# A change to a kernel

A Trainium2 kernel in raw Bass. Each change is traced through the code before it is run; then its result is given, and at the end why.

## The inputs

The reference program's inputs, by name, type and shape:

~~~text
L0_attn_x: float32 [8, 512, 128]
L0_attn_wq: float32 [16, 128, 8]
L0_attn_bq: float32 [16, 1, 8]
L0_attn_wk: float32 [16, 128, 8]
L0_attn_bk: float32 [16, 1, 8]
L0_attn_wv: float32 [16, 128, 8]
L0_attn_bv: float32 [16, 1, 8]
L0_attn_wo: float32 [128, 128]
L0_attn_bo: float32 [128]
L0_ffn_gate_w: float32 [8, 128]
L0_ffn_w1: float32 [8, 128, 512]
L0_ffn_w2: float32 [8, 512, 128]
L0_c: float32 [8, 128]
L0_wmod: float32 [128, 768]
L1_attn_Wq: float32 [128, 128]
L1_attn_bq: float32 [128]
L1_attn_Wd: float32 [128, 32]
L1_attn_bd: float32 [32]
L1_attn_Wu: float32 [32, 256]
L1_attn_bu: float32 [256]
L1_attn_Wo: float32 [128, 128]
L1_attn_bo: float32 [128]
L1_ffn_W1: float32 [8, 128, 512]
L1_ffn_b1: float32 [8, 512]
L1_ffn_W2: float32 [8, 512, 128]
L1_ffn_b2: float32 [8, 128]
L1_ffn_gate_W: float32 [128, 8]
L1_ffn_shared_W: float32 [128, 128]
L1_ffn_shared_b: float32 [128]
L1_ffn_gamma: float32 [128]
L1_ffn_beta: float32 [128]
L1_c: float32 [8, 128]
L1_wmod: float32 [128, 768]
~~~

## The kernel

This version passes the check below. Parts that the changes do not touch are left out, as marked.

~~~python
from contextlib import ExitStack
import concourse.bass as bass
from concourse import mybir
F32 = mybir.dt.float32
BF16 = mybir.dt.bfloat16
F32R = mybir.dt.float32r
ALU = mybir.AluOpType
ACT = mybir.ActivationFunctionType
AX = mybir.AxisListType
P = 128
B, T, D = 8, 512, 128
NT = T // P
H, HD = 16, 8
HG = 4
NG = H // HG
E, F = 8, 512
NF = F // P
KSEL = 2 * T // E
ROUNDS = KSEL // 8
EARLY = (B - 1) * E
EPS = 1e-5
UNITS = H * NT
PARTS = 3
TERMS = PARTS * PARTS
STACK = TERMS * HD
MROW = STACK
R = 32
RING = 16
SBANKS, TBANKS = 3, 2
QSLOTS = 5
SHIFT_A, SCALE_A, GATE_A, SHIFT_B, SCALE_B, GATE_B = range(6)
class Batch:
    def __init__(self, own, before=True, here=True, after=True):
        self.own, self.before, self.here, self.after = own, before, here, after
def as_bf16(bank):
    return bank[:].bitcast(BF16)
def window(tensor, offset, dims):
    return bass.AP(tensor=tensor, offset=offset, ap=dims)
def units_back(u, banks):
    return banks if u >= banks else UNITS + u - max(w for w in range(UNITS) if w % banks == u)
def settle(eng):
    eng.nop(nofuse=True)
def norm(nc, half, xin, mv, rstd, step, bb, out, ready):
    pool = nc.gpsimd
    def over_features(ap):
        return ap.unsqueeze(2).to_broadcast([P, NT, D])
# ... lines 47 to 67 left out
def scores_of(u, it):
    j = u // (HG * NT)
    if j < NG // 2:
        return it.own, j + NG // 2, it.here
    return it.own + 1, j - NG // 2, it.after
def program_attention(nc, io, keep, scratch, held):
    ctx = ExitStack()
    with ctx:
        def sb(name, shape, dt=F32):
            return ctx.enter_context(nc.sbuf_tensor(name, shape, dt))
        def pb(name, shape, dt=F32):
            return ctx.enter_context(nc.psum_tensor(name, shape, dt))
        def sem(name):
            held.append(nc.alloc_semaphore(name=name))
            return held[-1]
        x_all, probs_tok, pos_tok, mod, scale1, ident = (
            keep["x"], keep["probs"], keep["pos"], keep["mod"], keep["scale1"], keep["ident"])
# ... lines 85 to 93 left out
        gates = sb("gates", [P, 2, B, D])
        cT = sb("cT", [P, 2, B])
        siluT = sb("siluT", [P, 2, B])
        sig = sb("sig", [P, 2, B])
# ... lines 98 to 103 left out
        grow = sb("grow", [B, 7, D])
        ident_b = sb("ident_b", [P, P], BF16)
        ones = sb("ones", [48, T], BF16)
        half = sb("half", [P, NT])
        q_stack = [sb(f"q_stack{i}", [P, H, T], BF16) for i in range(2)]
        k_stack = [sb(f"k_stack{i}", [P, H, T], BF16) for i in range(2)]
        v_ext = [sb(f"v_ext{i}", [P, NT, H, 32]) for i in range(2)]
        probs = sb("p_ring", [P, RING, T])
        hT = sb("hT", [P, T])
        xh1 = sb("xh1", [P, NT, D])
        xh2 = sb("xh2", [P, NT, D])
        st1 = sb("st1", [P, NT, 6])
        mv1 = sb("mv1", [P, NT, 2])
        st2 = sb("st2", [P, NT, 6])
        mv2 = sb("mv2", [P, NT, 2])
        rstd1 = sb("rstd1", [P, 3, NT])
        rstd2 = sb("rstd2", [P, 3, NT])
        q_parts = sb("q_parts", [P, PARTS, T], BF16)
        k_parts = sb("k_parts", [P, PARTS, T], BF16)
        q_rest = sb("q_rest", [P, T])
        k_rest = sb("k_rest", [P, T])
        nmax = sb("nmax", [P, NG, HG * NT])
        m_rest = sb("m_rest", [P, HG * NT])
        m_parts = sb("m_parts", [P, NG, PARTS * HG * NT], BF16)
        m_rows = sb("m_rows", [PARTS * HG * NT, NG, P], BF16)
        att = sb("att", [P, 2, T])
        rec = sb("rec", [P, NG, NT, HG])
        att_tok = sb("att_tok", [P, NT, D])
        attT = sb("attT", [P, T])
        wo_gated = sb("wo_gated", [P, D])
        h2T = sb("h2T", [P, T])
        lg_max = sb("lg_max", [P, NT])
        lg = sb("lg", [P, NT, E])
        lg_exp = sb("lg_exp", [P, NT, E])
        lg_sum = sb("lg_sum", [P, NT])
        lg_inv = sb("lg_inv", [P, NT])
        prob_now = sb("prob_now", [P, NT, E])
        probT = sb("probT", [E, T])
        rows = [sb(f"rows{i}", [EARLY, T])[:] for i in range(2)]
        is_taken = sb("is_taken", [EARLY, T])
        rank = sb("rank", [EARLY, T])
        best = sb("best", [EARLY, 8])
        ps_s = [pb(f"ps_s{i}", [P, T]) for i in range(SBANKS)]
        ps_t = [pb(f"ps_t{i}", [P, T]) for i in range(TBANKS)]
        ps_av = pb("ps_av", [P, T])
        bank_a = pb("bank_a", [P, T])
        bank_b = pb("bank_b", [P, T])
        c_in = sem("c_in")
        wqkv_in = sem("wqkv_in")
        x0_in = sem("x0_in")
        x_in = sem("x_in")
        rest_in = sem("rest_in")
        ones_in = sem("ones_in")
        sig_e = sem("sig_e")
        silu = sem("silu")
        mod_mm = sem("mod_mm")
        mod_ready = sem("mod_ready")
        gate_mm = sem("gate_mm")
        gate_step = sem("gate_step")
        grow_ready = sem("grow_ready")
        grow_out = sem("grow_out")
        gates_in = sem("gates_in")
        consts = sem("consts")
        identb_ready = sem("identb_ready")
        st1_done = sem("st1_done")
        mv1_done = sem("mv1_done")
        r1_step = sem("r1_step")
        xh1_ready = sem("xh1_ready")
        hT_filled = sem("hT_filled")
        hT_ready = sem("hT_ready")
        q_filled = sem("q_filled")
        q1_ready = sem("q1_ready")
        q_rest_ready = sem("q_rest_ready")
        q2_ready = sem("q2_ready")
        q3_ready = sem("q3_ready")
        k_filled = sem("k_filled")
        k1_ready = sem("k1_ready")
        k_rest_ready = sem("k_rest_ready")
        k2_ready = sem("k2_ready")
        k3_ready = sem("k3_ready")
        v_filled = sem("v_filled")
        v_ready = sem("v_ready")
        q_saved = sem("q_saved")
        k_saved = sem("k_saved")
        stack_in = [sem(f"stack_in{j}") for j in range(NG)]
        s_filled = sem("s_filled")
        max_done = sem("max_done")
        t_filled = sem("t_filled")
        exp_done = sem("exp_done")
        av_done = sem("av_done")
        av_saved = sem("av_saved")
        m_step = sem("m_step")
        m_parts_ready = [sem(f"m_parts_ready{j}") for j in range(NG)]
        m_filled = [sem(f"m_filled{j}") for j in range(NG)]
        m_rows_ready = [sem(f"m_rows_ready{j}") for j in range(NG)]
        m_in = [sem(f"m_in{j}") for j in range(NG)]
        avT_filled = [sem(f"avT_filled{j}") for j in range(NG)]
        rec_done = [sem(f"rec_done{j}") for j in range(NG)]
        avT_read = [sem(f"avT_read{j}") for j in range(NG)]
        attT_filled = sem("attT_filled")
        attT_ready = sem("attT_ready")
        wog_ready = sem("wog_ready")
        xbias_ready = sem("xbias_ready")
        o_filled = sem("o_filled")
        x_ready = sem("x_ready")
        st2_done = sem("st2_done")
        mv2_done = sem("mv2_done")
        r2_step = sem("r2_step")
        xh2_ready = sem("xh2_ready")
        h2T_filled = sem("h2T_filled")
        h2T_ready = sem("h2T_ready")
        lg_filled = sem("lg_filled")
        lg_step = sem("lg_step")
        lg_ready = sem("lg_ready")
        lg_exp_ready = sem("lg_exp_ready")
        prob_inv = sem("prob_inv")
        prob_ready = sem("prob_ready")
        prob_kept = sem("prob_kept")
        pT_filled = sem("pT_filled")
        probT_ready = sem("probT_ready")
        probT_out = sem("probT_out")
        rows_in = sem("rows_in")
        best_found = sem("best_found")
        best_taken = sem("best_taken")
        rank_step = sem("rank_step")
        rank_ready = sem("rank_ready")
        pos_filled = sem("pos_filled")
        pos_ready = sem("pos_ready")
        block = ctx.enter_context(nc.Block())
        def pipeline(eng, iteration):
            iteration(Batch(-1, before=False, here=False), 1)
            iteration(Batch(0, before=False), 0)
            iteration(Batch(1), 1)
            with eng.Fori(0, (B - 4) // 2) as i:
                iteration(Batch(2 * i + 2), 0)
                iteration(Batch(2 * i + 3), 1)
            iteration(Batch(B - 2), B % 2)
            iteration(Batch(B - 1, after=False), (B - 1) % 2)
            iteration(Batch(B, here=False, after=False), B % 2)
        def tokens(ap):
            return ap.rearrange("p (t n) -> p t n", t=NT)
        @block.sync
        def _(sp):
            sp.dma_start(cT[:], io["cT"]).then_inc(c_in, 16)
            sp.dma_start(x_all[:, 0], io["x"][0].rearrange("(t p) d -> p t d", p=P)).then_inc(x0_in, 16)
            sp.dma_start(wmod[:], io["wmod"]).then_inc(c_in, 16)
            sp.dma_start(ident[:], io["ident"]).then_inc(c_in, 16)
            for tile, name in ((wq, "wq"), (wk, "wk"), (wv, "wv"), (bq, "bq"), (bk, "bk")):
                sp.dma_start(tile[:], io[name]).then_inc(wqkv_in, 16)
            sp.dma_start(bv[:], io["bv"].partition_broadcast(P)).then_inc(wqkv_in, 16)
            sp.dma_start(vectors[:], io["vectors"].partition_broadcast(B)).then_inc(rest_in, 16)
            sp.dma_start(wo[:], io["wo"]).then_inc(rest_in, 16)
            sp.dma_start(gate_w[:], io["gate_w"]).then_inc(rest_in, 16)
            sp.dma_start(x_all[:, 1:B], io["x"][1:B].rearrange("b (t p) d -> p b t d", p=P)).then_inc(x_in, 16)
            sp.wait_ge(consts, 1)
            for i in range(2):
                sp.dma_start(k_stack[i][MROW:MROW + PARTS], ones[:]).then_inc(ones_in, 16)
            def move_maxima(bb, j, par):
                sp.wait_ge(m_rows_ready[j], bb + 1)
                sp.dma_start(q_stack[par][MROW:MROW + PARTS, HG * j:HG * (j + 1), :],
                             m_rows[:, j, :]).then_inc(m_in[j], 16)
            def save_parts(parts, ready, saved, dram, slots, bb):
                for j in range(NG):
                    sp.wait_ge(stack_in[j], 32 * bb)
                    settle(sp)
                for c in range(PARTS):
                    sp.wait_ge(ready[c], bb + 1)
                    for slot in range(c, slots, PARTS):
                        sp.dma_start(dram.ap()[slot * HD:(slot + 1) * HD].rearrange("e h t -> h e t"),
                                     parts[:, c, :]).then_inc(saved, 16)
            def iteration(it, par):
                b, nxt, prev = it.own, it.own + 1, it.own - 1
                if it.here:
                    move_maxima(b, 1, par)
                if it.after:
                    save_parts(k_parts, (k1_ready, k2_ready, k3_ready), k_saved, scratch["k"], PARTS, nxt)
                    save_parts(q_parts, (q1_ready, q2_ready, q3_ready), q_saved, scratch["q"], QSLOTS, nxt)
                    if it.before:
                        sp.wait_ge(t_filled, UNITS * b)
                        settle(sp)
                    sp.wait_ge(k_saved, 16 * PARTS * (nxt + 1))
                    settle(sp)
                    sp.wait_ge(q_saved, 16 * QSLOTS * (nxt + 1))
                    settle(sp)
                    for j in range(NG):
                        n = HG * T
                        sp.dma_start(k_stack[1 - par][0:STACK, HG * j:HG * (j + 1), :],
                                     window(scratch["k"], n * j, [[0, PARTS], [H * T, PARTS * HD], [1, n]])
                                     ).then_inc(stack_in[j], 16)
                        sp.dma_start(q_stack[1 - par][0:STACK, HG * j:HG * (j + 1), :],
                                     window(scratch["q"], n * j, [[HD * H * T, PARTS], [H * T, PARTS * HD], [1, n]])
# ... lines 295 to 334 left out
                settle(pool)
                nc.gpsimd.tensor_copy(parts[:, 0, :], nmax[:, j, :]).then_inc(m_step, 1)
                pool.wait_ge(m_step, done + 1)
                nc.gpsimd.tensor_tensor(m_rest[:], nmax[:, j, :], parts[:, 0, :], ALU.subtract).then_inc(m_step, 1)
                pool.wait_ge(m_step, done + 2)
                settle(pool)
                nc.gpsimd.tensor_copy(parts[:, 1, :], m_rest[:]).then_inc(m_step, 1)
                pool.wait_ge(m_step, done + 3)
                nc.gpsimd.tensor_tensor(parts[:, 2, :], m_rest[:], parts[:, 1, :], ALU.subtract
                                        ).then_inc(m_parts_ready[j], 1)
            def iteration(it, par):
                b, nxt, prev = it.own, it.own + 1, it.own - 1
                if it.after:
                    pool.wait_ge(mv1_done, nxt + 1)
                    pool.wait_ge(hT_filled, nxt)
                    norm(nc, half, x_all[:, nxt], mv1, rstd1, r1_step, nxt, xh1, xh1_ready)
                if it.here:
                    maxima(b, 1)
                if it.after:
                    split(k_rest, k_rest_ready, k_parts, k2_ready, k3_ready, k_saved, PARTS, nxt)
                    split(q_rest, q_rest_ready, q_parts, q2_ready, q3_ready, q_saved, QSLOTS, nxt)
                if it.before:
                    pool.wait_ge(gates_in, 16)
                    pool.wait_ge(rest_in, 48)
                    pool.wait_ge(o_filled, prev)
                    nc.gpsimd.tensor_tensor(wo_gated[:], wo[:], gates[:, 0, prev, :], ALU.mult).then_inc(wog_ready, 1)
                    for t in range(NT):
                        last = nc.gpsimd.tensor_tensor(x_all[:, prev, t, :], x_all[:, prev, t, :],
                                                       gates[:, 1, prev, :], ALU.add)
                    last.then_inc(xbias_ready, 1)
                if it.here:
                    maxima(b, 2)
                if it.before:
                    pool.wait_ge(mv2_done, prev + 1)
                    pool.wait_ge(h2T_filled, prev)
                    norm(nc, half, x_all[:, prev], mv2, rstd2, r2_step, prev, xh2, xh2_ready)
                if it.here:
                    maxima(b, 3)
                if it.before:
                    pool.wait_ge(prob_ready, prev + 1)
                    settle(pool)
                    nc.gpsimd.tensor_copy(probs_tok[:, prev], prob_now[:]).then_inc(prob_kept, 1)
                if it.after:
                    maxima(nxt, 0)
            pipeline(pool, iteration)
        @block.scalar
        def _(act):
            act.wait_ge(c_in, 48)
            nc.scalar.activation(sig[:], cT[:], ACT.Exp, scale=-1.0).then_inc(sig_e, 1)
            def exponential(b, u):
                act.wait_ge(t_filled, UNITS * b + u + 1)
                if u % HG == 0 and not (isinstance(b, int) and b == 0 and u < RING):
                    act.wait_ge(av_done, H * b + (u - RING) // HG + 1)
                nc.scalar.activation(probs[:, u % RING, :], ps_t[u % TBANKS][:], ACT.Exp, scale=HD ** -0.5
                                     ).then_inc(exp_done, 1)
            def save_av(b, j):
                act.wait_ge(av_done, H * b + NT * (j + 1))
                if j >= 2:
                    act.wait_ge(avT_filled[j - 2], b + 1)
                else:
                    act.wait_ge(avT_filled[j + 2], b)
                nc.scalar.copy(att[:, j % 2, :], ps_av[:]).then_inc(av_saved, 1)
            def save_maxima(bb, j, bank):
                act.wait_ge(m_filled[j], bb + 1)
                act.wait_ge(m_in[j], 16 * bb)
                n = PARTS * HG * NT
                nc.scalar.copy(m_rows[:, j, :], as_bf16(bank)[0:n, 0:P]).then_inc(m_rows_ready[j], 1)
            def iteration(it, par):
                b, nxt, prev = it.own, it.own + 1, it.own - 1
                def shift_h():
                    act.wait_ge(hT_filled, nxt + 1)
                    act.wait_ge(v_filled, nxt)
                    act.wait_ge(mod_ready, 3)
                    nc.scalar.activation(hT[:], bank_a[:], ACT.Identity, scale=scale1[:, 0, 0, bass.ds(nxt, 1)],
                                         bias=mod[:, 0, SHIFT_A, bass.ds(nxt, 1)]).then_inc(hT_ready, 1)
                def first_part(which):
                    filled, saved, slots, parts, bank, bias, ready = {
                        "q": (q_filled, q_saved, QSLOTS, q_parts, bank_a, bq, q1_ready),
                        "k": (k_filled, k_saved, PARTS, k_parts, bank_b, bk, k1_ready)}[which]
                    act.wait_ge(filled, nxt + 1)
                    act.wait_ge(saved, 16 * slots * nxt)
                    act.wait_ge(wqkv_in, 96)
                    nc.scalar.activation(parts[:, 0, :], bank[:], ACT.Identity, bias=bias[:]).then_inc(ready, 1)
                def save_attT():
                    act.wait_ge(attT_filled, prev + 1)
                    act.wait_ge(o_filled, prev)
                    nc.scalar.copy(attT[:], bank_b[:]).then_inc(attT_ready, 1)
                def shift_h2():
                    act.wait_ge(h2T_filled, prev + 1)
                    act.wait_ge(lg_filled, prev)
                    nc.scalar.activation(h2T[:], bank_b[:], ACT.Identity, scale=scale1[:, 0, 1, bass.ds(prev, 1)],
                                         bias=mod[:, 0, SHIFT_B, bass.ds(prev, 1)]).then_inc(h2T_ready, 1)
                def exp_logits():
                    act.wait_ge(lg_ready, prev + 1)
                    act.wait_ge(prob_ready, prev)
                    nc.scalar.activation(lg_exp[:], lg[:], ACT.Exp).then_inc(lg_exp_ready, 1)
                def save_probT():
                    act.wait_ge(pT_filled, prev + 1)
                    act.wait_ge(probT_out, 16 * prev)
                    nc.scalar.copy(probT[:], bank_b[0:E, :]).then_inc(probT_ready, 1)
                work = {}
                if it.before:
                    work |= {5: lambda: save_av(prev, 3), 17: save_attT, 31: shift_h2, 37: exp_logits, 46: save_probT}
                if it.here:
                    work |= {7: lambda: save_maxima(b, 1, bank_b), 22: lambda: save_maxima(b, 2, bank_b),
                             38: lambda: save_maxima(b, 3, bank_b), 21: lambda: save_av(b, 0),
                             36: lambda: save_av(b, 1), 53: lambda: save_av(b, 2)}
                if it.after:
                    work |= {6: shift_h, 11: lambda: first_part("k"), 12: lambda: first_part("q"),
                             55: lambda: save_maxima(nxt, 0, bank_a)}
                for u in range(UNITS):
                    if it.here:
                        exponential(b, u)
                    if u in work:
                        work[u]()
            pipeline(act, iteration)
        @block.vector
        def _(dve):
            dve.wait_ge(sig_e, 1)
            nc.vector.tensor_scalar(sig[:], sig[:], 1.0, None, ALU.add).then_inc(silu, 1)
            dve.wait_ge(silu, 1)
            nc.vector.reciprocal(sig[:], sig[:]).then_inc(silu, 1)
            dve.wait_ge(silu, 2)
            nc.vector.tensor_tensor(siluT[:], cT[:], sig[:], ALU.mult).then_inc(silu, 1)
            nc.vector.tensor_copy(ident_b[:], ident[:]).then_inc(identb_ready, 1)
            def statistics(xin, st, mv, st_done, mv_done, bb):
                settle(dve)
                for t in range(NT):
                    last = nc.vector.bn_stats(st[:, t, :], xin[:, t, :])
                last.then_inc(st_done, 1)
                dve.wait_ge(st_done, bb + 1)
                settle(dve)
                for t in range(NT):
                    last = nc.vector.bn_aggr(mv[:, t, :], st[:, t, :])
                last.then_inc(mv_done, 1)
            def maximum(bs, js, v, u):
                dve.wait_ge(s_filled, UNITS * bs + HG * NT * js + v + 1)
                if v == 0:
                    dve.wait_ge(m_parts_ready[js], bs)
                n = (v % HG) * NT + v // HG
                nc.vector.tensor_reduce(nmax[:, js, n:n + 1], ps_s[u % SBANKS][:], AX.X, ALU.max, negate=True
                                        ).then_inc(max_done, 1)
            def mod_vectors():
                dve.wait_ge(mod_mm, 1)
                v = bank_b[:, 0:12 * B].rearrange("p (l c b) -> p l c b", l=2, c=6)
                nc.vector.tensor_copy(mod[:], v).then_inc(mod_ready, 1)
                nc.vector.tensor_scalar(scale1[:, :, 0, :], v[:, :, SCALE_A, :], 1.0, None, ALU.add
                                        ).then_inc(mod_ready, 1)
                nc.vector.tensor_scalar(scale1[:, :, 1, :], v[:, :, SCALE_B, :], 1.0, None, ALU.add
                                        ).then_inc(mod_ready, 1)
            def gate_rows():
                dve.wait_ge(gate_mm, 1)
                v = bank_b[0:B, :].rearrange("p (k d) -> p k d", k=4)
                nc.vector.tensor_copy(graw[:], v).then_inc(gate_step, 1)
                nc.vector.tensor_scalar(gstep[:], v, 0.0, 2.0, ALU.is_ge, ALU.mult).then_inc(gate_step, 1)
                dve.wait_ge(gate_step, 2)
                nc.vector.scalar_tensor_tensor(gabs[:], graw[:], -1.0, graw[:], ALU.mult, ALU.max).then_inc(gate_step, 1)
                nc.vector.tensor_scalar(gsign[:], gstep[:], -1.0, None, ALU.add).then_inc(gate_step, 1)
                dve.wait_ge(gate_step, 4)
                nc.vector.scalar_tensor_tensor(gclamp[:], gabs[:], 0.25, gsign[:], ALU.max, ALU.mult
                                               ).then_inc(gate_step, 1)
                dve.wait_ge(gate_step, 5)
                dve.wait_ge(rest_in, 48)
                for to, of, by in ((0, 0, None), (1, 0, 0), (2, 1, None), (3, 2, None), (4, 2, 1), (5, 3, 2), (6, 3, 3)):
                    if by is None:
                        nc.vector.tensor_copy(grow[:, to, :], gclamp[:, of, :]).then_inc(grow_ready, 1)
                    else:
                        nc.vector.tensor_tensor(grow[:, to, :], gclamp[:, of, :], vectors[:, by, :], ALU.mult
                                                ).then_inc(grow_ready, 1)
            def iteration(it, par):
                b, nxt, prev = it.own, it.own + 1, it.own - 1
                def rest(which):
# ... lines 507 to 556 left out
                    dve.wait_ge(prob_kept, prev)
                    nc.vector.tensor_tensor(prob_now[:], lg_exp[:], lg_inv[:].unsqueeze(2).to_broadcast([P, NT, E]),
                                            ALU.mult).then_inc(prob_ready, 1)
                if it.after:
                    if not it.here:
                        dve.wait_ge(x0_in, 16)
                    elif not it.before:
                        dve.wait_ge(x_in, 16)
                    dve.wait_ge(xh1_ready, nxt)
                    statistics(x_all[:, nxt], st1, mv1, st1_done, mv1_done, nxt)
                work = {}
                if it.after and not it.here:
                    work |= {0: mod_vectors, 19: gate_rows}
                if it.before:
                    work |= {9: lambda: normalise(prev, 3, bank_b), 22: residual, 35: logits, 40: router}
                if it.here:
                    work |= {26: lambda: normalise(b, 0, bank_a), 43: lambda: normalise(b, 1, bank_a),
                             59: lambda: normalise(b, 2, bank_b)}
                if it.after:
                    work |= {11: lambda: rest("k"), 13: lambda: rest("q"), 17: values}
                rounds = {}
                if it.here and not it.after:
                    rounds = {50: range(0, 2), 62: range(2, 5)}
                elif not it.here and it.before:
                    rounds = {3: range(5, 6), 15: range(6, 8), 28: range(8, 14), 37: range(14, 15),
                              50: range(15, ROUNDS)}
                for u in range(UNITS):
                    bs, js, there = scores_of(u, it)
                    if there:
                        maximum(bs, js, u % (HG * NT), u)
                    if u in work:
                        work[u]()
                    for n in rounds.get(u, ()):
                        if n == 0:
                            dve.wait_ge(rows_in, 16)
                        take_best(nc, rows, best[:], best_found, best_taken, n)
                if not it.here and it.before:
                    rank_taken(nc, rows, is_taken[:], rank[:], best_taken, rank_step, rank_ready)
                    dve.wait_ge(pos_filled, 1)
                    nc.vector.tensor_copy(
                        pos_tok[:, 0:B - 1], ps_s[0][:, 0:NT * EARLY].rearrange("p (t b e) -> p b t e", t=NT, b=B - 1)
                    ).then_inc(pos_ready, 1)
            pipeline(dve, iteration)
        @block.tensor
        def _(pe):
            def quarter(t):
                return slice(P * t, P * (t + 1))
            pe.wait_ge(c_in, 48)
            pe.wait_ge(silu, 3)
            for l in range(2):
                for c in range(6):
                    n = (6 * l + c) * B
                    last = nc.tensor.matmul(bank_b[:, n:n + B], wmod[:, l, c * D:(c + 1) * D], siluT[:, l, :],
                                            start=True, stop=True)
            last.then_inc(mod_mm, 1)
            def score(bs, js, v, u, par):
                if v == 0:
                    pe.wait_ge(stack_in[js], 32 * (bs + 1))
                done = UNITS * bs + HG * NT * js + v
                back = units_back(u, SBANKS)
                if not (isinstance(done, int) and done < back):
                    pe.wait_ge(max_done, done - back + 1)
                h, t = HG * js + v % HG, v // HG
                nc.tensor.matmul(ps_s[u % SBANKS][:], q_stack[par][0:STACK, h, quarter(t)], k_stack[par][0:STACK, h, :],
                                 start=True, stop=True).then_inc(s_filled, 1)
            def score_t(b, u, par):
                j, t, g = u // (HG * NT), u // HG % NT, u % HG
                if u % (HG * NT) == 0:
                    pe.wait_ge(m_in[j], 16 * (b + 1))
                    pe.wait_ge(ones_in, 32)
                if u >= TBANKS or not (isinstance(b, int) and b == 0):
                    pe.wait_ge(exp_done, UNITS * b + u - units_back(u, TBANKS) + 1)
                h = HG * j + g
                nc.tensor.matmul(ps_t[u % TBANKS][:], k_stack[par][0:STACK + PARTS, h, quarter(t)],
                                 q_stack[par][0:STACK + PARTS, h, :], start=True, stop=True).then_inc(t_filled, 1)
            def weigh(b, k, par):
                j, t = k // NT, k % NT
                pe.wait_ge(exp_done, UNITS * b + HG * (k + 1))
                pe.wait_ge(v_ready, b + 1)
                if t == 0:
                    pe.wait_ge(av_saved, NG * b + j)
                for g in range(HG):
                    last = nc.tensor.matmul(ps_av[32 * g:32 * (g + 1), :], v_ext[par][:, t, HG * j + g, :],
                                            probs[:, (HG * k + g) % RING, :], start=(t == 0), stop=(t == NT - 1))
                last.then_inc(av_done, 1)
            def transposes(bank, of, filled):
                for t in range(NT):
                    last = nc.tensor.transpose(bank[:, quarter(t)], of(t), ident[:])
                last.then_inc(filled, 1)
            def iteration(it, par):
                b, nxt, prev = it.own, it.own + 1, it.own - 1
                def free(*choices):
                    for there, s, n in choices:
                        if there:
                            pe.wait_ge(s, n)
                            return
                def norm_T():
                    pe.wait_ge(xh1_ready, nxt + 1)
                    free((it.here, m_rows_ready[0], b + 1))
                    transposes(bank_a, lambda t: xh1[:, t, :], hT_filled)
                def project_k():
                    pe.wait_ge(hT_ready, nxt + 1)
                    pe.wait_ge(wqkv_in, 96)
                    free((it.before, avT_read[3], prev + 1), (it.here, m_rows_ready[1], b + 1), (True, mod_ready, 3))
                    nc.tensor.matmul(bank_b[:], wk[:], hT[:], start=True, stop=True).then_inc(k_filled, 1)
                def project_q():
                    pe.wait_ge(hT_ready, nxt + 1)
                    nc.tensor.matmul(bank_a[:], wq[:], hT[:], start=True, stop=True).then_inc(q_filled, 1)
                def project_v():
                    free((True, q_rest_ready, nxt + 1))
                    for t in range(NT):
                        last = nc.tensor.matmul(bank_a[:, quarter(t)], hT[:, quarter(t)], wv[:], start=True, stop=True)
                    last.then_inc(v_filled, 1)
                def gate_products():
                    free((True, k_rest_ready, nxt + 1))
                    for k, (l, c) in enumerate(((0, GATE_A), (0, GATE_B), (1, GATE_A), (1, GATE_B))):
                        last = nc.tensor.matmul(bank_b[0:B, k * D:(k + 1) * D], siluT[:, l, :],
                                                wmod[:, l, c * D:(c + 1) * D], start=True, stop=True)
                    last.then_inc(gate_mm, 1)
                def heads_T(bb, j, bank, *choices):
                    free(*choices)
                    pe.wait_ge(av_saved, NG * bb + j + 1)
                    transposes(bank, lambda t: att[:, j % 2, quarter(t)], avT_filled[j])
# ... lines 680 to 686 left out
                def tokens_T():
                    pe.wait_ge(avT_read[3], prev + 1)
                    free((it.after, k_rest_ready, nxt + 1))
                    transposes(bank_b, lambda t: att_tok[:, t, :], attT_filled)
# ... lines 691 to 698 left out
                def norm2_T():
                    pe.wait_ge(xh2_ready, prev + 1)
                    free((it.here, m_rows_ready[2], b + 1), (True, attT_ready, prev + 1))
                    transposes(bank_b, lambda t: xh2[:, t, :], h2T_filled)
# ... lines 703 to 709 left out
                def probs_T():
                    pe.wait_ge(prob_ready, prev + 1)
                    free((it.here, m_rows_ready[3], b + 1), (True, h2T_ready, prev + 1))
                    for t in range(NT):
                        last = nc.tensor.transpose(bank_b[0:E, quarter(t)], prob_now[:, t, :], ident[:])
                    last.then_inc(pT_filled, 1)
# ... lines 716 to 757 left out
    def __init__(self, own, before=True, here=True, after=True, later=True):
        super().__init__(own, before, here, after)
        self.later = later
def program_experts(nc, io, keep, scratch, held):
    ctx = ExitStack()
    with ctx:
        def sb(name, shape, dt=F32):
            return ctx.enter_context(nc.sbuf_tensor(name, shape, dt))
        def pb(name, shape, dt=F32):
            return ctx.enter_context(nc.psum_tensor(name, shape, dt))
        def sem(name):
            held.append(nc.alloc_semaphore(name=name))
            return held[-1]
        x_all, probs_tok, pos_tok, mod, scale1, ident = (
            keep["x"], keep["probs"], keep["pos"], keep["mod"], keep["scale1"], keep["ident"])
# ... lines 773 to 900 left out
        Q = 4 * E
        SMALL = 16 * 13
        block = ctx.enter_context(nc.Block())
        def pipeline(eng, iteration):
            iteration(Stage(-2, False, False, False), 0)
            iteration(Stage(-1, False, False), 1)
            iteration(Stage(0, False), 0)
            iteration(Stage(1), 1)
            with eng.Fori(0, (B - 4) // 2) as i:
                iteration(Stage(2 * i + 2), 0)
                iteration(Stage(2 * i + 3), 1)
            iteration(Stage(B - 2, later=False), B % 2)
            iteration(Stage(B - 1, after=False, later=False), (B - 1) % 2)
            iteration(Stage(B, here=False, after=False, later=False), B % 2)
        def tokens(ap):
            return ap.rearrange("p (t n) -> p t n", t=NT)
        def quarter(t):
            return slice(P * t, P * (t + 1))
        def over_tokens(ap):
            return ap.unsqueeze(1).to_broadcast([P, NT, D])
        @block.sync
        def _(sp):
            sp.dma_start(slots[:], io["slots"].partition_broadcast(P)).then_inc(slots_in, 16)
            sp.dma_start(rows[0], scratch["probs"].ap()[B - 1]).then_inc(probs_in, 16)
            sp.dma_start(w1_0[:], io["w1_0"].rearrange("e d f -> d e f")).then_inc(w1_0_in, 16)
            sp.dma_start(w2_0[:], io["w2_0"].rearrange("e (n p) d -> p e n d", p=P)).then_inc(w2_0_in, 16)
            for tile, name in ((shared_b, "shared_b"), (lower, "lower")):
                sp.dma_start(tile[:], io[name].partition_broadcast(P)).then_inc(small_in, 16)
            for tile, name in ((block_mask, "block_mask"), (b1, "b1"), (b2, "b2"), (wq1, "wq1"), (bq1, "bq1"),
                               (wd, "wd"), (bd, "bd"), (wu, "wu"), (wo1, "wo1"), (gate1, "gate1"),
                               (shared_w, "shared_w")):
                sp.dma_start(tile[:], io[name]).then_inc(small_in, 16)
            for i in range(2):
                sp.dma_start(hid1[i][:], io["w1_1"][E // 2 * i:E // 2 * (i + 1)].rearrange("e d f -> d e f")
                             ).then_inc(w1_in, 16)
            sp.dma_start(w2_1[:], io["w2_1"].rearrange("e (n p) d -> p e n d", p=P)).then_inc(w2_in, 16)
            def gate_rows(tile, k, n, bb, loaded):
                sp.dma_start(tile, scratch["gates"].ap()[k:k + n, bass.ds(bb, 1), :].partition_broadcast(P)
                             ).then_inc(loaded, 16)
            gate_rows(gate_att1[:], 3, 2, 0, gate_att1_in)
            def iteration(it, par):
                nxt, nn, prev = it.own + 1, it.own + 2, it.own - 1
                if it.before:
                    sp.wait_ge(xb2_ready, prev)
                    sp.wait_ge(outg_ready, prev)
                    settle(sp)
                    gate_rows(gate_end[:], 5, 2, prev, gate_end_in)
                if it.later:
                    sp.wait_ge(gated0_ready, nn)
                    settle(sp)
                    gate_rows(gate0[:], 2, 1, nn, gate0_in)
                if it.after and it.later:
                    sp.wait_ge(xb1_ready, nxt + 1)
                    sp.wait_ge(wo1g_ready, nxt + 1)
                    settle(sp)
                    gate_rows(gate_att1[:], 3, 2, nxt + 1, gate_att1_in)
                if it.before:
                    sp.wait_ge(out_ready, prev + 1)
                    sp.dma_start(io["out"][prev].rearrange("(t p) d -> p t d", p=P), x_done[:]).then_inc(stored, 16)
            pipeline(sp, iteration)
            sp.wait_ge(stored, 16 * B)
        @block.gpsimd
        def _(pool):
            nc.gpsimd.memset(half[:], -0.5).then_inc(consts, 1)
            pool.wait_ge(consts, 1)
            nc.gpsimd.memset(latent[R:R + 1, :], 1.0).then_inc(consts, 1)
            pool.wait_ge(consts, 2)
            nc.gpsimd.memset(v1[:, :, D:D + 1], 1.0).then_inc(consts, 1)
            pool.wait_ge(consts, 3)
            def add_vector(bb, row, ready):
                settle(pool)
                for t in range(NT):
                    last = nc.gpsimd.tensor_tensor(x_all[:, bb, t, :], x_all[:, bb, t, :], row, ALU.add)
                last.then_inc(ready, 1)
            def norm_a(m):
                pool.wait_ge(mva_done, m + 1)
                pool.wait_ge(xha_split, m)
                norm(nc, half, x_all[:, m], mv_a, rs_a, ra_step, m, xh_a, xha_ready)
            def split_w1():
                pool.wait_ge(w1_in, 32)
                for i in range(2):
                    half_of = slice(E // 2 * i, E // 2 * (i + 1))
                    nc.gpsimd.tensor_copy(w1_high[:, half_of], hid1[i][:]).then_inc(w1_step, 1)
                    pool.wait_ge(w1_step, i + 1)
                    nc.gpsimd.tensor_tensor(w1_low[:, half_of], hid1[i][:], w1_high[:, half_of], ALU.subtract
                                            ).then_inc(w1_ready, 1)
            def iteration(it, par):
                b, nxt, nn, prev = it.own, it.own + 1, it.own + 2, it.own - 1
                if it.later and (it.here or not it.after):
                    norm_a(nn)
                if it.after:
                    pool.wait_ge(mvb_done, nxt + 1)
                    pool.wait_ge(hT1_filled, nxt)
                    norm(nc, half, x_all[:, nxt], mv_b, rs_b, rb_step, nxt, xh_b, xhb_ready)
                elif it.later:
                    norm_a(1)
                    split_w1()
                if it.after:
                    pool.wait_ge(xhb_ready, nxt + 1)
                    pool.wait_ge(gate_att1_in, 16 * (nxt + 1))
                    add_vector(nxt, gate_att1[:, 1, :], xb1_ready)
                    pool.wait_ge(o1_filled, nxt)
                    pool.wait_ge(small_in, SMALL)
                    nc.gpsimd.tensor_tensor(wo1_gated[:], wo1[:], gate_att1[:, 0, :], ALU.mult).then_inc(wo1g_ready, 1)
                if it.before:
                    pool.wait_ge(gate_end_in, 16 * (prev + 1))
                    add_vector(prev, gate_end[:, 1, :], xb2_ready)
                    pool.wait_ge(mvo_done, prev + 1)
                    pool.wait_ge(out_ready, prev)
                    norm(nc, half, acc[1 - par][:], mv_o, rs_o, ro_step, prev, xh_o, xho_ready)
                if it.after:
                    pool.wait_ge(qexp_ready, nxt + 1)
                    pool.wait_ge(qpos_ready, nxt + 1)
                    nc.gpsimd.tensor_tensor(q_exp[:], q_exp[:], q_pos[:], ALU.add).then_inc(qphi_ready, 1)
                    pool.wait_ge(mvf_done, nxt + 1)
                    pool.wait_ge(hTf_filled, nxt)
                    norm(nc, half, x_all[:, nxt], mv_f, rs_f, rf_step, nxt, xh_f, xhf_ready)
                if it.later:
                    pool.wait_ge(gated0_ready, nn + 1)
                    settle(pool)
                    nc.gpsimd.tensor_tensor(x_all[:, nn], x_all[:, nn], gated0[:], ALU.add).then_inc(x0_ready, 1)
            pipeline(pool, iteration)
# ... lines 1023 to 1040 left out
                def gelu0(e):
                    act.wait_ge(z0_filled, E * nn + e + 1)
                    if e >= 2 or not (isinstance(nn, int) and nn == 0):
                        act.wait_ge(y0_filled, E * nn + e - 1)
                    nc.scalar.activation(hid0[e % 2][:].rearrange("p n k -> p (n k)"), a0[:], ACT.Gelu
                                         ).then_inc(hid0_ready, 1)
                def save_gselT(e):
                    bank = a1 if it.here else ps_z[0]
                    act.wait_ge(t_filled, E * nn + e + 1)
                    if e >= 2 or not (isinstance(nn, int) and nn == 0):
                        act.wait_ge(sc_filled, E * nn + e - 1)
                    nc.scalar.copy(gselT[e % 2][:], bank[:]).then_inc(gselT_ready, 1)
                def shift_1():
                    act.wait_ge(hT1_filled, nxt + 1)
                    act.wait_ge(q1_filled, nxt)
                    nc.scalar.activation(hT1[:], b0_[:], ACT.Identity, scale=scale1[:, 1, 0, bass.ds(nxt, 1)],
                                         bias=mod[:, 1, SHIFT_A, bass.ds(nxt, 1)]).then_inc(hT1_ready, 1)
                def save_latent():
                    act.wait_ge(lat_filled, nxt + 1)
                    act.wait_ge(uv_filled, nxt)
                    act.wait_ge(small_in, SMALL)
                    nc.scalar.activation(latent[0:R, :], b1_[0:R, :], ACT.Identity, bias=bd[:]).then_inc(lat_ready, 1)
                def q_positive():
                    act.wait_ge(q1_filled, nxt + 1)
                    act.wait_ge(qphi_ready, nxt)
                    nc.scalar.activation(q_pos[:], b0_[:], ACT.Relu, bias=bq1[:]).then_inc(qpos_ready, 1)
                def exp_qk():
                    act.wait_ge(qmin_ready, nxt + 1)
                    nc.scalar.activation(q_exp[:], q_exp[:], ACT.Exp).then_inc(qexp_ready, 1)
                    act.wait_ge(kmin_ready, nxt + 1)
                    nc.scalar.activation(k_exp[:], k_exp[:], ACT.Exp).then_inc(kexp_ready, 1)
                def save_v1():
                    act.wait_ge(uv_filled, nxt + 1)
                    act.wait_ge(ctx_filled, nxt)
                    nc.scalar.copy(v1[:, :, 0:D], tokens(b0_[:])).then_inc(v1_ready, 1)
                def save_attT1():
                    act.wait_ge(attT1_filled, nxt + 1)
                    act.wait_ge(o1_filled, nxt)
                    nc.scalar.copy(attT1[:], b0_[:]).then_inc(attT1_ready, 1)
# ... lines 1080 to 1089 left out
                def exp_router():
                    act.wait_ge(lshift_ready, nxt + 1)
                    act.wait_ge(comb_ready, nxt)
                    nc.scalar.activation(lexp[:], lshift[:], ACT.Exp).then_inc(lexp_ready, 1)
                def gelu_shared():
                    act.wait_ge(sh_ready, nxt + 1)
                    nc.scalar.activation(sh[:], sh[:], ACT.Gelu).then_inc(shg_ready, 1)
                def save_combT():
                    act.wait_ge(combT_filled, nxt + 1)
                    act.wait_ge(b2_filled, nxt)
                    nc.scalar.copy(combT[:], b1_[0:E, :]).then_inc(combT_ready, 1)
# ... lines 1101 to 1123 left out
            def statistics(xin_, st, mv, st_done, mv_done, bb, read):
                dve.wait_ge(read, bb)
                settle(dve)
                for t in range(NT):
                    last = nc.vector.bn_stats(st[:, t, :], xin_[:, t, :])
                last.then_inc(st_done, 1)
                dve.wait_ge(st_done, bb + 1)
                settle(dve)
                for t in range(NT):
                    last = nc.vector.bn_aggr(mv[:, t, :], st[:, t, :])
                last.then_inc(mv_done, 1)
# ... lines 1135 to 1148 left out
                def finish_stats():
                    dve.wait_ge(o_added, E * b)
                    statistics(acc[1 - par], st_o, mv_o, sto_done, mvo_done, prev, xho_ready)
# ... lines 1152 to 1160 left out
                def start_b():
                    dve.wait_ge(x0_ready, nxt + 1)
                    statistics(x_all[:, nxt], st_b, mv_b, stb_done, mvb_done, nxt, xhb_ready)
# ... lines 1164 to 1171 left out
                def start_a(m):
                    statistics(x_all[:, m], st_a, mv_a, sta_done, mva_done, m, xha_ready)
                def split_a(m):
                    dve.wait_ge(xha_ready, m + 1)
                    dve.wait_ge(g_filled, 2 * m)
                    nc.vector.tensor_copy(xha_high[:], xh_a[:]).then_inc(xha_rounded, 1)
                    dve.wait_ge(xha_rounded, m + 1)
                    nc.vector.tensor_tensor(xha_low[:], xh_a[:], xha_high[:], ALU.subtract).then_inc(xha_split, 1)
                def split_f():
                    dve.wait_ge(hTf_rounded, nxt + 1)
                    nc.vector.tensor_tensor(hTf_low[1 - par][:], hT_f[:], hTf_high[1 - par][:], ALU.subtract
                                            ).then_inc(hTf_split, 1)
# ... lines 1184 to 1190 left out
                def save_y0(e):
                    dve.wait_ge(y0_filled, E * nn + e + 1)
                    if e >= 2 or not (isinstance(nn, int) and nn == 0):
                        dve.wait_ge(sc_filled, E * nn + e - 1)
                    nc.vector.tensor_copy(y0[e % 2][:], a1[:, 0:D]).then_inc(y0_ready, 1)
                def gate_0():
                    dve.wait_ge(sc_filled, E * (nn + 1))
                    dve.wait_ge(x0_ready, nn)
                    dve.wait_ge(gate0_in, 16 * (nn + 1))
                    nc.vector.tensor_tensor(gated0[:], tokens(a2[:]), over_tokens(gate0[:]), ALU.mult
                                            ).then_inc(gated0_ready, 1)
                def take_last(n):
                    if n == 0:
                        dve.wait_ge(probs_in, 16)
                    take_best(nc, rows, best[:], best_found, best_taken, n)
                def place_last():
                    dve.wait_ge(pos_filled, 1)
                    nc.vector.tensor_copy(pos_tok[:, B - 1], ps_o[:, 0:NT * E].rearrange("p (t e) -> p t e", t=NT)
                                          ).then_inc(pos_ready, 1)
                def q_negative():
                    if not it.here:
                        dve.wait_ge(small_in, SMALL)
                    dve.wait_ge(qpos_ready, nxt + 1)
                    dve.wait_ge(num_filled, nxt)
                    nc.vector.tensor_scalar(q_exp[:], b0_[:], bq1[:], 0.0, ALU.add, ALU.min).then_inc(qmin_ready, 1)
                def k_negative():
                    dve.wait_ge(uk_filled, nxt + 1)
                    dve.wait_ge(kphi_ready, nxt)
                    nc.vector.tensor_scalar(k_exp[:], b1_[:], 0.0, None, ALU.min).then_inc(kmin_ready, 1)
                def k_features():
                    dve.wait_ge(kexp_ready, nxt + 1)
                    dve.wait_ge(ctx_filled, nxt)
                    nc.vector.scalar_tensor_tensor(k_phi[:].rearrange("p t n -> p (t n)"), b1_[:], 0.0, k_exp[:],
                                                   ALU.max, ALU.add).then_inc(kphi_ready, 1)
                def mask_context():
                    dve.wait_ge(ctx_filled, nxt + 1)
                    dve.wait_ge(num_filled, nxt)
                    nc.vector.tensor_tensor(context[:, 0:P], b1_[:, 0:P], block_mask[:, 0:P], ALU.mult)
                    nc.vector.tensor_scalar(context[:, P:P + H], block_mask[:, P:P + H], b1_[:, P:P + 1], None,
                                            ALU.mult).then_inc(ctx_ready, 1)
# ... lines 1231 to 1258 left out
                    def step(n, ins):
                        ins.then_inc(top_step, 1)
                        dve.wait_ge(top_step, done + n)
                    def of(ap, axis):
                        return ap.unsqueeze(axis).to_broadcast([P, NT, E, E])
# ... lines 1264 to 1282 left out
                def shared():
                    dve.wait_ge(sh_filled, nxt + 1)
                    dve.wait_ge(acc_ready, nxt)
                    nc.vector.tensor_tensor(sh[:], tokens(b0_[:]), over_tokens(shared_b[:]), ALU.add
                                            ).then_inc(sh_ready, 1)
# ... lines 1288 to 1362 left out
            def transposes(bank, of, filled):
                for t in range(NT):
                    last = nc.tensor.transpose(bank[:, quarter(t)], of(t), ident[:])
                last.then_inc(filled, 1)
            def by_token(bank, lhs, rhs, width, filled):
                for t in range(NT):
                    last = nc.tensor.matmul(bank[:, width * t:width * (t + 1)], lhs(t), rhs, start=True, stop=True)
                last.then_inc(filled, 1)
# ... lines 1371 to 1426 left out
                def place_last():
                    pe.wait_ge(rank_ready, 1)
                    for t in range(NT):
                        last = nc.tensor.transpose(ps_o[:, E * t:E * (t + 1)], rank[:, quarter(t)], ident[0:E, 0:E])
                    last.then_inc(pos_filled, 1)
# ... lines 1432 to 1437 left out
                def latents():
                    pe.wait_ge(hT1_ready, nxt + 1)
                    pe.wait_ge(combT_ready, nxt)
                    nc.tensor.matmul(b1_[0:R, :], wd[:], hT1[:], start=True, stop=True).then_inc(lat_filled, 1)
                def queries():
                    nc.tensor.matmul(b0_[:], wq1[:], hT1[:], start=True, stop=True).then_inc(q1_filled, 1)
                def keys():
                    pe.wait_ge(lat_ready, nxt + 1)
                    by_token(b1_, lambda t: latent[:, quarter(t)], wu[:, 0:D], D, uk_filled)
                def values():
                    pe.wait_ge(qpos_ready, nxt + 1)
                    pe.wait_ge(qmin_ready, nxt + 1)
                    by_token(b0_, lambda t: latent[:, quarter(t)], wu[:, D:2 * D], D, uv_filled)
# ... lines 1451 to 1466 left out
                def att_T():
                    pe.wait_ge(att1_ready, nxt + 1)
                    transposes(b0_, lambda t: att1[:, t, :], attT1_filled)
                def project_o():
                    pe.wait_ge(attT1_ready, nxt + 1)
                    pe.wait_ge(wo1g_ready, nxt + 1)
                    by_token(b1_, lambda t: attT1[:, quarter(t)], wo1_gated[:], D, o1_filled)
                def norm2_T():
                    pe.wait_ge(xhf_ready, nxt + 1)
                    transposes(b0_, lambda t: xh_f[:, t, :], hTf_filled)
                def logits():
                    pe.wait_ge(hTf_ready, nxt + 1)
                    pe.wait_ge(x1_ready, nxt + 1)
                    by_token(b1_, lambda t: hT_f[:, quarter(t)], gate1[:], E, l_filled)
                def shared():
                    by_token(b0_, lambda t: hT_f[:, quarter(t)], shared_w[:], D, sh_filled)
                def comb_T():
                    pe.wait_ge(comb_ready, nxt + 1)
                    for t in range(NT):
                        last = nc.tensor.transpose(b1_[0:E, quarter(t)], comb[1 - par][:, t, :], ident[:])
                    last.then_inc(combT_filled, 1)
                def biases():
                    pe.wait_ge(combT_ready, nxt + 1)
                    pe.wait_ge(sh_ready, nxt + 1)
                    by_token(b0_, lambda t: combT[:, quarter(t)], b2[:], D, b2_filled)
# ... lines 1492 to 1526 left out
def build(nc, io):
    scratch = {"k": nc.dram_tensor("k_parts_dram", (PARTS * HD, H, T), BF16, kind="Internal"),
               "q": nc.dram_tensor("q_parts_dram", (QSLOTS * HD, H, T), BF16, kind="Internal"),
               "gates": nc.dram_tensor("gates_dram", (7, B, D), F32, kind="Internal"),
               "probs": nc.dram_tensor("probs_dram", (B, E, T), F32, kind="Internal")}
    with ExitStack() as ctx:
        shapes = {"x": [P, B, NT, D], "probs": [P, B, NT, E], "pos": [P, B, NT, E], "mod": [P, 2, 6, B], "scale1": [P, 2, 2, B],
                  "ident": [P, P]}
        keep = {name: ctx.enter_context(nc.sbuf_tensor(name, shape, F32)) for name, shape in shapes.items()}
        held = []
        program_attention(nc, io, keep, scratch, held)
        nc.all_engine_barrier()
        nc.clear_and_free_semaphores(held)
        nc.all_engine_barrier()
        program_experts(nc, io, keep, scratch, [])
def laid_out(v):
    import numpy as np
    eye = np.eye(P, dtype=np.float32)
    head = np.arange(P) // HD
    return {
        "x": v["L0_attn_x"],
        "cT": np.stack([v["L0_c"].T, v["L1_c"].T], 1),
        "wmod": np.stack([v["L0_wmod"], v["L1_wmod"]], 1),
        "ident": eye,
# ... lines 1551 to 1580 left out
def kernel(**inputs):
# ... lines 1582 to 1587 left out
    io = {name[3:]: nc.dram_tensor(name, a.shape, mybir.dt.from_np(a.dtype), kind="ExternalInput").ap()
          for name, a in arrays.items()}
    io["out"] = nc.dram_tensor("out_x", (B, T, D), F32, kind="ExternalOutput").ap()
    build(nc, io)
    result = run_bass_kernel_spmd(nc, [arrays], core_ids=[0])
    return result.results[0]["out_x"]
~~~

## The check

Each version is built for the chip and then run in the instruction-level simulator with its race detector on. The run must end, and the outputs must be finite and agree with the reference within bounds. A version can fail by a data race, a semaphore race, a deadlock, NaN or inf, wrong values, a read of memory that it has not written, or a refusal by the build. The simulator fills memory that was never written with NaN and refuses most reads of bytes that still belong to an earlier tile.

## Change 1, to the kernel above

~~~diff
--- before.py
+++ after.py
@@ -148,6 +148,7 @@
         ps_av = pb("ps_av", [P, T])
         bank_a = pb("bank_a", [P, T])
         bank_b = pb("bank_b", [P, T])
+        cT_in = sem("cT_in")
         c_in = sem("c_in")
         wqkv_in = sem("wqkv_in")
         x0_in = sem("x0_in")
@@ -244,7 +245,7 @@
             return ap.rearrange("p (t n) -> p t n", t=NT)
         @block.sync
         def _(sp):
-            sp.dma_start(cT[:], io["cT"]).then_inc(c_in, 16)
+            sp.dma_start(cT[:], io["cT"]).then_inc(cT_in, 16)
             sp.dma_start(x_all[:, 0], io["x"][0].rearrange("(t p) d -> p t d", p=P)).then_inc(x0_in, 16)
             sp.dma_start(wmod[:], io["wmod"]).then_inc(c_in, 16)
             sp.dma_start(ident[:], io["ident"]).then_inc(c_in, 16)
@@ -379,7 +380,7 @@
             pipeline(pool, iteration)
         @block.scalar
         def _(act):
-            act.wait_ge(c_in, 48)
+            act.wait_ge(cT_in, 16)
             nc.scalar.activation(sig[:], cT[:], ACT.Exp, scale=-1.0).then_inc(sig_e, 1)
             def exponential(b, u):
                 act.wait_ge(t_filled, UNITS * b + u + 1)
@@ -456,6 +457,7 @@
             nc.vector.reciprocal(sig[:], sig[:]).then_inc(silu, 1)
             dve.wait_ge(silu, 2)
             nc.vector.tensor_tensor(siluT[:], cT[:], sig[:], ALU.mult).then_inc(silu, 1)
+            dve.wait_ge(c_in, 32)
             nc.vector.tensor_copy(ident_b[:], ident[:]).then_inc(identb_ready, 1)
             def statistics(xin, st, mv, st_done, mv_done, bb):
                 settle(dve)
@@ -601,7 +603,7 @@
         def _(pe):
             def quarter(t):
                 return slice(P * t, P * (t + 1))
-            pe.wait_ge(c_in, 48)
+            pe.wait_ge(c_in, 32)
             pe.wait_ge(silu, 3)
             for l in range(2):
                 for c in range(6):
~~~

### Trace

1. The diff, hunk by hunk.
 - Hunk 1 adds `cT_in = sem("cT_in")`, one semaphore entered in `held`.
 - Hunk 2 makes the load of `cT` increment `cT_in` instead of `c_in`.
 - Hunk 3 changes the scalar queue's first wait from `c_in` 48 to `cT_in` 16.
 - Hunk 4 adds `dve.wait_ge(c_in, 32)` on the vector queue before the copy of `ident` into `ident_b`.
 - Hunk 5 lowers the tensor queue's first wait from `c_in` 48 to 32.
 - No shape, bank or buffer changes.

2. Counts. The increments of `c_in` are now `wmod` (16) and `ident` (16), total 32. `cT_in` receives one 16. The printed waits are `cT_in` 16 on scalar, `c_in` 32 on vector and `c_in` 32 on tensor. Could 32 be met with one load still partial? Two DMAs share `c_in`, and the Trainium skill's DMA page warns that an intermediate count can mix their engine completions. Here 32 is the full total and nothing increments `c_in` later, so every increment of both loads must have landed. The same holds for `cT_in` at 16, with a single DMA.

3. Is any wait for 48 left on `c_in`? The printed text has two, `act.wait_ge(c_in, 48)` and `pe.wait_ge(c_in, 48)`, and both are replaced. The start of the gpsimd block lies in the omitted lines 295 to 334. The printed gpsimd body takes its inputs through `gates_in`, `rest_in`, `mv1_done` and the like, and names none of `cT`, `wmod` or `ident`. The omitted lines are not guessed at.

4. Scalar queue. `sig = Exp(-cT)` reads `cT` after `cT_in` 16, so its bytes have landed. The old wait also covered `wmod` and `ident`. Does a later scalar instruction lean on that? The printed ones of the attention phase read `ps_t`, `ps_av`, `bank_a`, `bank_b`, `scale1`, `mod`, `bq`, `bk` and `lg`. `scale1` and `mod` come through `mod_ready` 3, the biases through `wqkv_in` 96. None reads `wmod` or `ident` directly, so the dropped coverage has no printed user here.

5. Vector queue, first trip. `dve.wait_ge(sig_e, 1)` follows the Exp, which itself followed `cT_in` 16. `sig + 1` makes `silu` 1, the reciprocal makes it 2, and the product makes it 3. The product reads `cT`; is the load ordered before it? The chain is load, `cT_in`, Exp, `sig_e`, vector wait, so yes. `sig` is read after `silu` 2, which its last writer set.

6. The copy of `ident`. Formerly it was covered only transitively, through the scalar wait on 48; `sig_e` now says nothing about `ident`. Would it read NaN from an unlanded load? The added `dve.wait_ge(c_in, 32)` sits directly before `tensor_copy(ident_b[:], ident[:])`, and step 2 shows that 32 includes the whole `ident` load. `identb_ready` rises after it.

7. Tensor queue. `c_in` 32 covers `wmod` for the modulation products and `ident` for every later transpose that uses it. `siluT` is covered by `silu` 3. Does the queue read `cT`? No printed tensor instruction does; `gate_products` uses `siluT` and `wmod`. The bank used, `bank_b`, is unchanged.

8. Could the new wait deadlock? The sync queue issues `cT`, `x0`, `wmod` and `ident` before its first wait, `sp.wait_ge(consts, 1)`. No load depends on a compute engine. The vector wait therefore ends, and by then `silu` is already 3, so the tensor queue is not held by it. Middle and last trips, inside and after `Fori`, contain no `c_in` or `cT_in` use, so counts per batch do not shift.

9. Semaphore supply and clearing. The attention phase lists 105 before the change: 73 single and eight groups of `NG` = 4. It has 106 now, below the 256 that the Trainium skill's overview gives per core. `cT_in` goes through `sem()`, so `clear_and_free_semaphores(held)` clears it after `all_engine_barrier()`. Its load and its only wait lie before that barrier, and no clear races them.

10. Memory reuse in the expert phase. Could a load still be in flight when `cT` or `wmod` bytes are handed on? Scalar waited for the full `cT` load and tensor for the full `wmod` load before reaching the barrier. `ident` stays in `keep`.

11. Weighing. No fault follows from the printed lines. The riskiest access is the vector read of `ident`, whose transitive cover was removed; `dve.wait_ge(c_in, 32)` closes it. The remaining doubt is an omitted wait on the old total of 48, which would hang. The forecast is that the version passes.

Verdict before the run: it passes the check (chance of passing: 96 in 100).

### Result

The version passed the check.

## Why change 1 passed

A near version read memory that it had not written, or went out of bounds:

~~~text
RuntimeError: Attempt to read data for sbuf tensor ident (id: 11) accessed memory that's uninitialized
~~~

From that version to this one:

~~~diff
--- before.py
+++ after.py
@@ -458,4 +458,5 @@
             dve.wait_ge(silu, 2)
             nc.vector.tensor_tensor(siluT[:], cT[:], sig[:], ALU.mult).then_inc(silu, 1)
+            dve.wait_ge(c_in, 32)
             nc.vector.tensor_copy(ident_b[:], ident[:]).then_inc(identb_ready, 1)
             def statistics(xin, st, mv, st_done, mv_done, bb):
~~~

The riskiest place is the vector queue's `tensor_copy(ident_b[:], ident[:])`. It had no wait of its own on the load of `ident`. In the passing kernel, `act.wait_ge(c_in, 48)` stood before the Exp that raises `sig_e`, and `dve.wait_ge(sig_e, 1)` passed that guarantee to the vector queue: 48 meant `cT`, `wmod` and `ident` had all landed. With the scalar wait now on `cT_in` 16, `sig_e` proves only that `cT` arrived.

The line that keeps the copy right is `dve.wait_ge(c_in, 32)`. Only `wmod` and `ident` still increment `c_in`, 16 each, so 32 is the whole total. The Trainium skill's DMA page says that only the full increment shows that the data has landed; that page and the code's counts decide the case.

The near version differs by that one line and stopped with "Attempt to read data for sbuf tensor ident (id: 11) accessed memory that's uninitialized". The message names the tensor but not the reader. The copy into `ident_b` is the likely reader, since the missing wait stands directly before it and the tensor queue keeps its own `c_in` wait. The sync queue issues both loads before its first wait, so the added wait cannot deadlock. No run on a chip is shown.

The trace in hindsight. The forecast was right. Step 6 decided it: it found that the vector queue's cover for `ident` was transitive, had been lost, and was restored by the added wait, and step 2 showed that 32 is the full total. The semaphore counts in step 9 recount correctly: 73 single plus eight groups of 4 make 105, then 106.

Step 8 is false in "by then `silu` is already 3". The product has been issued before the wait, but nothing there waits for its completion; `silu` reaches 3 independently of `c_in`, so no deadlock follows.

Step 3 left the start of the gpsimd block open, and step 11 kept a doubt about an omitted wait for 48 on `c_in`. The result settles that doubt: such a wait could never be met, and the run ended.

To carry over. When one load is moved off a shared DMA semaphore and an engine's wait is narrowed, list every engine that relied on that wait through a later semaphore. Check that each such reader is now ordered, by its own wait or through a later semaphore, after the new full total of the loads it reads.
